# Newton–Schulz kernel: A transposed by Vector-engine blocks and SBUF-to-SBUF DMA, fp32 product in place of the split float32r one, and statistics interleaved with the polynomial work

A Trainium2 kernel in raw Bass, reviewed for correctness before it was run.

## The reference

~~~python
import numpy as np
import jax
import jax.numpy as jnp
def _softmax(x, axis=-1):
    return jax.nn.softmax(x, axis=axis)
def _gelu(x):
    return jax.nn.gelu(x, approximate=True)
def _silu(x):
    return jax.nn.silu(x)
def _sigmoid(x):
    return jax.nn.sigmoid(x)
def _layernorm(x, axis=-1, eps=1e-5):
    m = jnp.mean(x, axis=axis, keepdims=True)
    v = jnp.var(x, axis=axis, keepdims=True)
    return (x - m) / jnp.sqrt(v + eps)
def _scatter_add(tgt, idx, src, axis=0):
    return tgt.at[idx].add(src)
def _segment_sum(src, seg, n):
    return jax.ops.segment_sum(src, seg, n)
kernel_name = 'mk_conv_preact_d1_conv_nchw32_8ea0cf'
def setup_inputs(seed: int = 0):
    np.random.seed(seed)
    _w = jnp.asarray
    def _rec_inputs():
        import jax
        import jax.numpy as jnp
        _gk = jax.random.key(seed)
        x = 0.007807 + 0.1251 * jax.random.normal(jax.random.fold_in(_gk, 1), (32, 32, 128, 128), jnp.float32)
        return x
    x = _rec_inputs()
    def _L0_conv_setup():
        import jax, jax.numpy as jnp
        import numpy as np
        NUM_ITER = 5
        B_S, C, N_C = (32, 32, 128)
        key = jax.random.key(seed)
        X = jax.random.normal(key, (B_S, C, N_C, N_C), dtype=jnp.float32)
        A = jnp.einsum('bcij,bckj->bcik', X, X) / N_C
        A = A + 0.001 * jnp.eye(N_C, dtype=jnp.float32)
        return {'A': A}
    _L0_conv_all = _L0_conv_setup()
    _L0_conv_in = {k: v for k, v in _L0_conv_all.items() if k in ()}
    del _L0_conv_all
    return {
        "x": x,
    }
def reference(x):
    import jax
    import jax.numpy as jnp
    def _L0_conv_ref(A):
        import jax, jax.numpy as jnp
        import numpy as np
        NUM_ITER = 5
        B_S, C, N_C = (32, 32, 128)
        b_s, c, n_c, _ = A.shape
        A2 = A.reshape(b_s * c, n_c, n_c)
        normA = jnp.sqrt(jnp.sum(A2 * A2, axis=(1, 2)))
        Y = A2 / normA[:, None, None]
        I = jnp.eye(n_c, dtype=A.dtype)[None]
        Z = jnp.broadcast_to(I, A2.shape)
        for _ in range(NUM_ITER):
            T = 0.5 * (3.0 * I - jnp.matmul(Z, Y))
            Y = jnp.matmul(Y, T)
            Z = jnp.matmul(T, Z)
        sA = Y * jnp.sqrt(normA)[:, None, None]
        return sA.reshape(b_s, c, n_c, n_c)
    def _gn(v, G=16, eps=1e-5):
        B_, C_, H_, W_ = v.shape
        g = v.reshape(B_, G, C_ // G, H_, W_)
        m = jnp.mean(g, axis=(2, 3, 4), keepdims=True)
        s = jnp.var(g, axis=(2, 3, 4), keepdims=True)
        return ((g - m) / jnp.sqrt(s + eps)).reshape(v.shape)
    def _ln_c(v, eps=1e-6):
        m = jnp.mean(v, axis=1, keepdims=True)
        s = jnp.var(v, axis=1, keepdims=True)
        return (v - m) / jnp.sqrt(s + eps)
    def _ln_t(v, eps=1e-5):
        m = jnp.mean(v, axis=-1, keepdims=True)
        s = jnp.var(v, axis=-1, keepdims=True)
        return (v - m) / jnp.sqrt(s + eps)
    def _to_tokens(v):
        B_, C_, H_, W_ = v.shape
        return v.reshape(B_, C_, H_ * W_).transpose(0, 2, 1)
    def _from_tokens(t, like):
        B_, C_, H_, W_ = like.shape
        return t.transpose(0, 2, 1).reshape(B_, C_, H_, W_)
    x = x + _L0_conv_ref(_gn(x))
    return x
_drawn_inputs = setup_inputs
def setup_inputs(seed=0):
    import zlib
    import numpy as np
    out = dict(_drawn_inputs(seed))
    spreads = {}
    factors = {}
    for name, (base, spread) in spreads.items():
        noise = np.random.default_rng([zlib.crc32(name.encode()), seed]).standard_normal(out[name].shape)
        drawn = base * np.exp(spread * noise) if base else spread * noise
        out[name] = jnp.asarray(drawn.astype(out[name].dtype))
    for name, factor in factors.items():
        out[name] = (out[name] * factor).astype(out[name].dtype)
    return out
~~~

## The kernel before

This version passed the check below.

~~~python
from contextlib import ExitStack
import concourse.bass as bass
from concourse import mybir
F32 = mybir.dt.float32
F32R = mybir.dt.float32r
ALU = mybir.AluOpType
ACT = mybir.ActivationFunctionType
AX_X = mybir.AxisListType.X
N = 128
BATCH_MATS = 4
BATCHES = 4
STEP_MATS = BATCH_MATS * BATCHES
GROUP_MATS = 2
GROUPS = STEP_MATS // GROUP_MATS
GN_EPS = 1e-5
BN = 6
P1, P0 = -4.5, 3.375
H1, H0 = -8.625, 24.609375
Q_SCALE = 16.0
def newton_schulz_kernel(nc, x, out):
    mats = x.shape[0] * x.shape[1]
    steps = mats // STEP_MATS
    pairs = steps // 2
    assert steps % 2 == 0 and pairs >= 3 and x.shape[2] == x.shape[3] == N
    x_dram = x.rearrange("b c i j -> (b c) i j").rearrange("(k h m) i j -> k h i m j", h=2, m=STEP_MATS)
    out_dram = out.rearrange("b c i j -> (b c) i j").rearrange("(k h m) i j -> k h i m j", h=2, m=STEP_MATS)
    with ExitStack() as ctx:
        def sb(name, shape, dt=F32):
            return ctx.enter_context(nc.sbuf_tensor(name, shape, dt))
        def sem(name):
            return ctx.enter_context(nc.semaphore(name))
        x_sb = sb("x_sb", [N, 2, STEP_MATS, N])
        a_n = sb("a_n", [N, STEP_MATS, N])
        a_t = sb("a_t", [N, STEP_MATS, N])
        g1 = sb("g1", [N, STEP_MATS, N])
        h1 = sb("h1", [N, STEP_MATS, N])
        p_n = sb("p_n", [N, STEP_MATS, N])
        p_t = sb("p_t", [N, STEP_MATS, N])
        z_n = sb("z_n", [N, STEP_MATS, N])
        wy_t = sb("wy_t", [N, STEP_MATS, 2, N])
        w_n = sb("w_n", [N, STEP_MATS, N])
        g2 = sb("g2", [N, STEP_MATS, N])
        h2 = sb("h2", [N, STEP_MATS, N])
        q_n = sb("q_n", [N, STEP_MATS, N])
        vy_t = sb("vy_t", [N, STEP_MATS, 2, N])
        t5_n = g2
        q_hi, q_lo = sb("q_hi", [N, STEP_MATS, N], F32R), sb("q_lo", [N, STEP_MATS, N], F32R)
        wy_hi, wy_lo = sb("wy_hi", [N, STEP_MATS, 2, N], F32R), sb("wy_lo", [N, STEP_MATS, 2, N], F32R)
        eye = sb("eye", [N, BATCH_MATS, N])
        eye_p0 = sb("eye_p0", [N, BATCH_MATS, N])
        eye_h0 = sb("eye_h0", [N, BATCH_MATS, N])
        eye_15 = sb("eye_15", [N, BATCH_MATS, N])
        mean_w = sb("mean_w", [N, N])
        sum_w = sb("sum_w", [N, N])
        stats = sb("stats", [N, STEP_MATS, BN])
        mean_sum = sb("mean_sum", [N, GROUPS])
        mean = sb("mean", [N, GROUPS])
        dev = sb("dev", [N, GROUPS, 4])
        dev_sq = sb("dev_sq", [N, GROUPS, 4])
        sq_part = sb("sq_part", [N, GROUPS, 4])
        sq_row = sb("sq_row", [N, STEP_MATS])
        var_eps = sb("var_eps", [N, GROUPS])
        group_sq = sb("group_sq", [N, GROUPS])
        roots_sq = sb("roots_sq", [N, STEP_MATS + GROUPS])
        roots_0 = sb("roots_0", [N, STEP_MATS + GROUPS])
        roots_inv = sb("roots_inv", [N, STEP_MATS + GROUPS])
        roots_quot = sb("roots_quot", [N, STEP_MATS + GROUPS])
        roots_2x = sb("roots_2x", [N, STEP_MATS + GROUPS])
        half_inv = sb("half_inv", [N, STEP_MATS])
        a_scale = sb("a_scale", [N, STEP_MATS])
        fourth_0 = sb("fourth_0", [N, STEP_MATS])
        fourth_inv = sb("fourth_inv", [N, STEP_MATS])
        fourth_quot = sb("fourth_quot", [N, STEP_MATS])
        fourth_sum = sb("fourth_sum", [N, STEP_MATS])
        out_scale = sb("out_scale", [N, 2, STEP_MATS])
        bank = [ctx.enter_context(nc.psum_tensor(f"bank{i}", [N, BATCH_MATS, N], F32)) for i in range(8)]
        extra = [bank[BATCHES + b % 3] for b in range(BATCHES)]
        mean_ps = bank[7][:, 1, 0:GROUPS]
        sq_ps = bank[7][:, 0, 0:STEP_MATS]
        x_loaded = [sem("x_loaded_even"), sem("x_loaded_odd")]
        out_stored = [sem("out_stored_even"), sem("out_stored_odd")]
        consts_ready, eye_zeroed, eye_ready = sem("consts_ready"), sem("eye_zeroed"), sem("eye_ready")
        at_ps, at_ready = sem("at_ps"), sem("at_ready")
        aa_ps, p1_ready = sem("aa_ps"), sem("p1_ready")
        pt1_ps, pt1_ready = sem("pt1_ps"), sem("pt1_ready")
        pp1_ps, z_ready = sem("pp1_ps"), sem("z_ready")
        y2t_ps, y2t_ready = sem("y2t_ps"), sem("y2t_ready")
        w2_ps, w_ready = sem("w2_ps"), sem("w_ready")
        wt_ps, wt_ready = sem("wt_ps"), sem("wt_ready")
        ww_ps, p2_ready = sem("ww_ps"), sem("p2_ready")
        pt2_ps, pt2_ready = sem("pt2_ps"), sem("pt2_ready")
        pp2_ps, q_ready = sem("pp2_ps"), sem("q_ready")
        wy_hi_ready, wy_lo_ready = sem("wy_hi_ready"), sem("wy_lo_ready")
        q_hi_ready, q_lo_ready = sem("q_hi_ready"), sem("q_lo_ready")
        vy_ps, vy_ready = sem("vy_ps"), sem("vy_ready")
        w4_ps, t5_ready = sem("w4_ps"), sem("t5_ready")
        y5_ps, out_ready = sem("y5_ps"), sem("out_ready")
        g1_scaled, h1_scaled, g1_ready, h1_ready = sem("g1_scaled"), sem("h1_scaled"), sem("g1_ready"), sem("h1_ready")
        gh2_ready = sem("gh2_ready")
        a_ready = sem("a_ready")
        stats_done, mean_summed, mean_ps_ready, mean_ready = (
            sem("stats_done"), sem("mean_summed"), sem("mean_ps_ready"), sem("mean_ready"))
        small = sem("small")
        sq_summed, sq_ps_ready = sem("sq_summed"), sem("sq_ps_ready")
        roots_in, roots_out = sem("roots_in"), sem("roots_out")
        norm_ready, fourth_out = sem("norm_ready"), sem("fourth_out")
        def mm(b):
            return range(b * BATCH_MATS, (b + 1) * BATCH_MATS)
        def bs(b):
            return slice(b * BATCH_MATS, (b + 1) * BATCH_MATS)
        def batches_done(k, h, b):
            return k * (2 * BATCHES) + (h * BATCHES + b + 1)
        def steps_done(k, h):
            return k * 2 + (h + 1)
        def before(k, h):
            if h == 1:
                return k, 0
            return None if isinstance(k, int) and k == 0 else (k - 1, 1)
        def after(k, h):
            if h == 0:
                return k, 1
            return None if isinstance(k, int) and k == pairs - 1 else (k + 1, 0)
        def all_steps(eng, step):
            for h in range(2):
                step(0, h)
            with eng.Fori(1, pairs - 1) as k:
                for h in range(2):
                    step(k, h)
            for h in range(2):
                step(pairs - 1, h)
        block = ctx.enter_context(nc.Block())
        @block.sync
        def _(sp):
            def load(k, h):
                for b in range(BATCHES):
                    sp.dma_start(x_sb[:, h, bs(b)], x_dram[k, h, :, bs(b)]).then_inc(x_loaded[h], 16)
            for h in range(2):
                load(0, h)
            def step(k, h):
                for b in range(BATCHES):
                    sp.wait_ge(out_ready, batches_done(k, h, b))
                    sp.dma_start(out_dram[k, h, :, bs(b)], x_sb[:, h, bs(b)]).then_inc(out_stored[h], 16)
                if not (isinstance(k, int) and k == pairs - 1):
                    sp.wait_ge(out_stored[h], k * (16 * BATCHES) + 16 * BATCHES)
                    load(k + 1, h)
            all_steps(sp, step)
            for h in range(2):
                sp.wait_ge(out_stored[h], 16 * BATCHES * pairs)
        @block.gpsimd
        def _(pool):
            nc.gpsimd.memset(eye[:], 0.0).then_inc(eye_zeroed, 1)
            pool.wait_ge(eye_zeroed, 1)
            nc.gpsimd.affine_select(out=eye[:], in_=eye[:], compare_op=ALU.not_equal, fill=1.0, base=0,
                                    pattern=[[0, BATCH_MATS], [-1, N]], channel_multiplier=1).then_inc(eye_ready, 1)
            pool.wait_ge(consts_ready, 5)
            def poly_terms(k, h):
                for b in range(BATCHES):
                    done = batches_done(k, h, b)
                    pool.wait_ge(g1_scaled, done)
                    nc.gpsimd.tensor_tensor(g1[:, bs(b)], g1[:, bs(b)], eye_p0[:], ALU.add).then_inc(g1_ready, 1)
                    pool.wait_ge(h1_scaled, done)
                    nc.gpsimd.tensor_tensor(h1[:, bs(b)], h1[:, bs(b)], eye_h0[:], ALU.add).then_inc(h1_ready, 1)
            poly_terms(0, 0)
            def tails(k, h, full, head, needs, dst, ready):
                for b in range(BATCHES):
                    pool.wait_ge(needs, batches_done(k, h, b))
                    nc.gpsimd.tensor_tensor(dst(b), full(b), head(b), ALU.subtract).then_inc(ready, 1)
            def step(k, h):
                tails(k, h, lambda b: wy_t[:, bs(b)], lambda b: wy_hi[:, bs(b)].bitcast(F32), wy_hi_ready,
                      lambda b: wy_lo[:, bs(b)], wy_lo_ready)
                tails(k, h, lambda b: q_n[:, bs(b)], lambda b: q_hi[:, bs(b)].bitcast(F32), q_hi_ready,
                      lambda b: q_lo[:, bs(b)], q_lo_ready)
                if after(k, h):
                    poly_terms(*after(k, h))
            all_steps(pool, step)
        @block.scalar
        def _(act):
            def roots(k, h):
                done = steps_done(k, h)
                act.wait_ge(roots_in, done)
                nc.scalar.activation(roots_0[:], roots_sq[:], ACT.Sqrt).then_inc(roots_out, 1)
            def fourth_roots(k, h):
                act.wait_ge(norm_ready, steps_done(k, h))
                nc.scalar.activation(fourth_0[:], roots_2x[:, 0:STEP_MATS], ACT.Sqrt, scale=0.5).then_inc(fourth_out, 1)
            def copies(k, h, src_ps, dst, ready, scale=1.0):
                for b in range(BATCHES):
                    act.wait_ge(src_ps, batches_done(k, h, b))
                    nc.scalar.activation(dst(b), bank[b][:], ACT.Copy, scale=scale).then_inc(ready, 1)
            def heads(k, h, src, needs, dst, ready):
                for b in range(BATCHES):
                    act.wait_ge(needs, batches_done(k, h, b))
                    nc.scalar.activation(dst(b), src(b), ACT.Copy).then_inc(ready, 1)
            def poly_multiples(k, h):
                prev = before(k, h)
                for b in range(BATCHES):
                    act.wait_ge(a_ready, batches_done(k, h, b))
                    if prev:
                        act.wait_ge(p1_ready, batches_done(*prev, b))
                    nc.scalar.activation(g1[:, bs(b)], a_n[:, bs(b)], ACT.Copy, scale=P1).then_inc(g1_scaled, 1)
                    if prev:
                        act.wait_ge(z_ready, batches_done(*prev, b))
                    nc.scalar.activation(h1[:, bs(b)], a_n[:, bs(b)], ACT.Copy, scale=H1).then_inc(h1_scaled, 1)
            def step(k, h):
                copies(k, h, at_ps, lambda b: a_t[:, bs(b)], at_ready)
                copies(k, h, pt1_ps, lambda b: p_t[:, bs(b)], pt1_ready)
                copies(k, h, y2t_ps, lambda b: wy_t[:, bs(b), 1], y2t_ready)
                copies(k, h, w2_ps, lambda b: w_n[:, bs(b)], w_ready, 1.0 / Q_SCALE ** 2)
                copies(k, h, wt_ps, lambda b: wy_t[:, bs(b), 0], wt_ready)
                heads(k, h, lambda b: wy_t[:, bs(b)], wt_ready, lambda b: wy_hi[:, bs(b)], wy_hi_ready)
                copies(k, h, pt2_ps, lambda b: p_t[:, bs(b)], pt2_ready)
                heads(k, h, lambda b: q_n[:, bs(b)], q_ready, lambda b: q_hi[:, bs(b)], q_hi_ready)
                if after(k, h):
                    roots(*after(k, h))
                    fourth_roots(*after(k, h))
                for b in range(BATCHES):
                    act.wait_ge(vy_ps, batches_done(k, h, b))
                    for i, ps in enumerate((bank[b], extra[b])):
                        m0 = b * BATCH_MATS + 2 * i
                        nc.scalar.activation(vy_t[:, m0:m0 + 2].rearrange("p m c j -> p (m c) j"), ps[:],
                                             ACT.Copy).then_inc(vy_ready, 1)
                if after(k, h):
                    poly_multiples(*after(k, h))
            roots(0, 0)
            fourth_roots(0, 0)
            poly_multiples(0, 0)
            all_steps(act, step)
        @block.vector
        def _(dve):
            nc.vector.memset(mean_w[:], 1.0 / (4 * N)).then_inc(consts_ready, 1)
            nc.vector.memset(sum_w[:], 1.0).then_inc(consts_ready, 1)
            dve.wait_ge(eye_ready, 1)
            for tile, value in ((eye_p0, P0), (eye_h0, H0), (eye_15, 1.5)):
                nc.vector.tensor_scalar(tile[:], eye[:], value, None, ALU.mult).then_inc(consts_ready, 1)
            dve.wait_ge(consts_ready, 5)
            SMALLS = 14
            def statistics(k, h):
                dve.wait_ge(x_loaded[h], k * (16 * BATCHES) + 16 * BATCHES)
                for m in range(STEP_MATS):
                    nc.vector.bn_stats(stats[:, m], x_sb[:, h, m]).then_inc(stats_done, 1)
                dve.wait_ge(stats_done, k * (2 * STEP_MATS) + (h + 1) * STEP_MATS)
                parts = stats[:].rearrange("p (g c) (r s) -> p g (c r) s", c=GROUP_MATS, s=3)
                nc.vector.tensor_reduce(mean_sum[:], parts[:, :, :, 1], AX_X, ALU.add).then_inc(mean_summed, 1)
            def squares(k, h):
                base = k * (2 * SMALLS) + h * SMALLS
                parts = stats[:].rearrange("p (g c) (r s) -> p g (c r) s", c=GROUP_MATS, s=3)
                dve.wait_ge(mean_ps_ready, steps_done(k, h))
                nc.vector.tensor_copy(mean[:], mean_ps).then_inc(mean_ready, 1)
                dve.wait_ge(mean_ready, steps_done(k, h))
                nc.vector.tensor_tensor(dev[:], parts[:, :, :, 1],
                                        mean[:].unsqueeze(2).broadcast_to([N, GROUPS, 4]), ALU.subtract).then_inc(small, 1)
                dve.wait_ge(small, base + 1)
                nc.vector.scalar_tensor_tensor(dev_sq[:], dev[:], float(N // 2), dev[:], ALU.mult, ALU.mult).then_inc(small, 1)
                dve.wait_ge(small, base + 2)
                nc.vector.tensor_tensor(sq_part[:], parts[:, :, :, 2], dev_sq[:], ALU.add).then_inc(small, 1)
                dve.wait_ge(small, base + 3)
                nc.vector.tensor_reduce(sq_row[:], sq_part[:].rearrange("p g (c r) -> p (g c) r", r=2),
                                        AX_X, ALU.add).then_inc(sq_summed, 1)
            def scales(k, h):
                base = k * (2 * SMALLS) + h * SMALLS
                norms, rstd = slice(0, STEP_MATS), slice(STEP_MATS, STEP_MATS + GROUPS)
                by_group = sq_ps.rearrange("p (g c) -> p g c", c=GROUP_MATS)
                def of_mats(tile_ap):
                    return tile_ap.rearrange("p (g c) -> p g c", c=GROUP_MATS)
                def spread(tile_ap):
                    return tile_ap.unsqueeze(2).broadcast_to([N, GROUPS, GROUP_MATS])
                dve.wait_ge(sq_ps_ready, steps_done(k, h))
                nc.vector.tensor_reduce(group_sq[:], by_group, AX_X, ALU.add).then_inc(small, 1)
                dve.wait_ge(small, base + 4)
                nc.vector.tensor_scalar(var_eps[:], group_sq[:], 1.0 / (GROUP_MATS * N * N), GN_EPS,
                                        ALU.mult, ALU.add).then_inc(small, 1)
                dve.wait_ge(small, base + 5)
                nc.vector.reciprocal(roots_sq[:, rstd], var_eps[:]).then_inc(small, 1)
                dve.wait_ge(small, base + 6)
                nc.vector.tensor_tensor(of_mats(roots_sq[:, norms]), by_group, spread(roots_sq[:, rstd]),
                                        ALU.mult).then_inc(roots_in, 1)
                dve.wait_ge(roots_out, steps_done(k, h))
                nc.vector.reciprocal(roots_inv[:], roots_0[:]).then_inc(small, 1)
                dve.wait_ge(small, base + 7)
                nc.vector.tensor_tensor(roots_quot[:], roots_sq[:], roots_inv[:], ALU.mult).then_inc(small, 1)
                dve.wait_ge(small, base + 8)
                nc.vector.tensor_tensor(roots_2x[:], roots_quot[:], roots_0[:], ALU.add).then_inc(norm_ready, 1)
                dve.wait_ge(norm_ready, steps_done(k, h))
                nc.vector.reciprocal(half_inv[:], roots_2x[:, norms]).then_inc(small, 1)
                dve.wait_ge(small, base + 9)
                nc.vector.tensor_tensor(of_mats(a_scale[:]), of_mats(half_inv[:]), spread(roots_2x[:, rstd]),
                                        ALU.mult).then_inc(small, 1)
                dve.wait_ge(fourth_out, steps_done(k, h))
                nc.vector.reciprocal(fourth_inv[:], fourth_0[:]).then_inc(small, 1)
                dve.wait_ge(small, base + 11)
                nc.vector.scalar_tensor_tensor(fourth_quot[:], roots_2x[:, norms], 0.5, fourth_inv[:],
                                               ALU.mult, ALU.mult).then_inc(small, 1)
                dve.wait_ge(small, base + 12)
                nc.vector.tensor_tensor(fourth_sum[:], fourth_quot[:], fourth_0[:], ALU.add).then_inc(small, 1)
                dve.wait_ge(small, base + 13)
                nc.vector.tensor_scalar(out_scale[:, h], fourth_sum[:], 0.5 / Q_SCALE ** 2, None, ALU.mult).then_inc(small, 1)
            def make_a(k, h):
                dve.wait_ge(small, k * (2 * SMALLS) + (h + 1) * SMALLS)
                for m in range(STEP_MATS):
                    g = m // GROUP_MATS
                    ins = nc.vector.tensor_scalar(a_n[:, m], x_sb[:, h, m], mean[:, g:g + 1], a_scale[:, m:m + 1],
                                                  ALU.subtract, ALU.mult)
                    if m % BATCH_MATS == BATCH_MATS - 1:
                        ins.then_inc(a_ready, 1)
            def step(k, h):
                for b in range(BATCHES):
                    dve.wait_ge(g1_ready, batches_done(k, h, b))
                    dve.wait_ge(aa_ps, batches_done(k, h, b))
                    nc.vector.tensor_tensor(p_n[:, bs(b)], bank[b][:], g1[:, bs(b)], ALU.add).then_inc(p1_ready, 1)
                for b in range(BATCHES):
                    dve.wait_ge(h1_ready, batches_done(k, h, b))
                    dve.wait_ge(pp1_ps, batches_done(k, h, b))
                    nc.vector.tensor_tensor(z_n[:, bs(b)], bank[b][:], h1[:, bs(b)], ALU.add).then_inc(z_ready, 1)
                if after(k, h):
                    statistics(*after(k, h))
                for b in range(BATCHES):
                    dve.wait_ge(w_ready, batches_done(k, h, b))
                    nc.vector.scalar_tensor_tensor(g2[:, bs(b)], w_n[:, bs(b)], P1, eye_p0[:], ALU.mult, ALU.add).then_inc(gh2_ready, 1)
                    nc.vector.scalar_tensor_tensor(h2[:, bs(b)], w_n[:, bs(b)], H1, eye_h0[:], ALU.mult, ALU.add).then_inc(gh2_ready, 1)
                if after(k, h):
                    squares(*after(k, h))
                for b in range(BATCHES):
                    dve.wait_ge(gh2_ready, k * (4 * BATCHES) + 2 * (h + 1) * BATCHES)
                    dve.wait_ge(ww_ps, batches_done(k, h, b))
                    nc.vector.tensor_tensor(p_n[:, bs(b)], bank[b][:], g2[:, bs(b)], ALU.add).then_inc(p2_ready, 1)
                for b in range(BATCHES):
                    dve.wait_ge(pp2_ps, batches_done(k, h, b))
                    nc.vector.tensor_tensor(q_n[:, bs(b)], bank[b][:], h2[:, bs(b)], ALU.add).then_inc(q_ready, 1)
                if after(k, h):
                    scales(*after(k, h))
                    make_a(*after(k, h))
                for b in range(BATCHES):
                    dve.wait_ge(w4_ps, batches_done(k, h, b))
                    nc.vector.scalar_tensor_tensor(t5_n[:, bs(b)], bank[b][:], -0.5 / Q_SCALE ** 2, eye_15[:],
                                                   ALU.mult, ALU.add).then_inc(t5_ready, 1)
                for b in range(BATCHES):
                    dve.wait_ge(y5_ps, batches_done(k, h, b))
                    for i, m in enumerate(mm(b)):
                        ins = nc.vector.scalar_tensor_tensor(x_sb[:, h, m], bank[b][:, i], out_scale[:, h, m:m + 1],
                                                             x_sb[:, h, m], ALU.mult, ALU.add)
                    ins.then_inc(out_ready, 1)
            statistics(0, 0)
            squares(0, 0)
            scales(0, 0)
            make_a(0, 0)
            all_steps(dve, step)
        @block.tensor
        def _(pe):
            def mean_product(k, h):
                pe.wait_ge(mean_summed, steps_done(k, h))
                nc.tensor.matmul(mean_ps, mean_w[:], mean_sum[:], start=True, stop=True).then_inc(mean_ps_ready, 1)
            def sq_product(k, h):
                pe.wait_ge(sq_summed, steps_done(k, h))
                nc.tensor.matmul(sq_ps, sum_w[:], sq_row[:], start=True, stop=True).then_inc(sq_ps_ready, 1)
            def transposes(k, h, src, needs, signals):
                for b in range(BATCHES):
                    pe.wait_ge(needs, batches_done(k, h, b))
                    for i, m in enumerate(mm(b)):
                        ins = nc.tensor.transpose(bank[b][:, i], src[:, m], eye[:, 0])
                    ins.then_inc(signals, 1)
            def products(k, h, lhs_t, rhs, needs, signals):
                for b in range(BATCHES):
                    pe.wait_ge(needs, batches_done(k, h, b))
                    for i, m in enumerate(mm(b)):
                        ins = nc.tensor.matmul(bank[b][:, i], lhs_t(m), rhs(m), start=True, stop=True)
                    ins.then_inc(signals, 1)
            def step(k, h):
                prev, nxt = before(k, h), after(k, h)
                for b in range(BATCHES):
                    pe.wait_ge(a_ready, batches_done(k, h, b))
                    if prev:
                        pe.wait_ge(out_ready, batches_done(*prev, b))
                    for i, m in enumerate(mm(b)):
                        ins = nc.tensor.transpose(bank[b][:, i], a_n[:, m], eye[:, 0])
                    ins.then_inc(at_ps, 1)
                products(k, h, lambda m: a_t[:, m], lambda m: a_n[:, m], at_ready, aa_ps)
                transposes(k, h, p_n, p1_ready, pt1_ps)
                products(k, h, lambda m: p_t[:, m], lambda m: p_n[:, m], pt1_ready, pp1_ps)
                products(k, h, lambda m: z_n[:, m], lambda m: a_t[:, m], z_ready, y2t_ps)
                products(k, h, lambda m: wy_t[:, m, 1], lambda m: z_n[:, m], y2t_ready, w2_ps)
                transposes(k, h, w_n, w_ready, wt_ps)
                if nxt:
                    mean_product(*nxt)
                products(k, h, lambda m: wy_t[:, m, 0], lambda m: w_n[:, m], wt_ready, ww_ps)
                transposes(k, h, p_n, p2_ready, pt2_ps)
                if nxt:
                    sq_product(*nxt)
                products(k, h, lambda m: p_t[:, m], lambda m: p_n[:, m], pt2_ready, pp2_ps)
                for b in range(BATCHES):
                    pe.wait_ge(q_lo_ready, batches_done(k, h, b))
                    if b >= 3:
                        pe.wait_ge(vy_ready, k * (4 * BATCHES) + 2 * (h * BATCHES + b - 2))
                    for i, m in enumerate(mm(b)):
                        ps = (bank[b], extra[b])[i // 2]
                        half = (i % 2) * 2
                        nc.tensor.matmul(ps[:, half:half + 2], q_hi[:, m], wy_lo[:, m], start=True, stop=False)
                        nc.tensor.matmul(ps[:, half:half + 2], q_hi[:, m], wy_hi[:, m], start=False, stop=False)
                        ins = nc.tensor.matmul(ps[:, half:half + 2], q_lo[:, m], wy_hi[:, m], start=False, stop=True)
                    ins.then_inc(vy_ps, 1)
                for b in range(BATCHES):
                    pe.wait_ge(vy_ready, k * (4 * BATCHES) + (2 * (h * BATCHES + b) + 2))
                    for i, m in enumerate(mm(b)):
                        ins = nc.tensor.matmul(bank[b][:, i], vy_t[:, m, 0], q_n[:, m], start=True, stop=True)
                    ins.then_inc(w4_ps, 1)
                products(k, h, lambda m: vy_t[:, m, 1], lambda m: t5_n[:, m], t5_ready, y5_ps)
            pe.wait_ge(consts_ready, 2)
            mean_product(0, 0)
            sq_product(0, 0)
            pe.wait_ge(eye_ready, 1)
            all_steps(pe, step)
_INS = ['x']
_OUTS = [((32, 32, 128, 128), 'float32')]
def kernel(**inputs):
    import numpy as _np
    import concourse.bacc as _bacc
    from concourse import mybir as _mybir
    from concourse.bass_utils import run_bass_kernel_spmd as _run
    nc = _bacc.Bacc("TRN2", target_bir_lowering=False, num_devices=1)
    arrays, args = {}, []
    for name in _INS:
        a = _np.ascontiguousarray(inputs[name])
        arrays[f"in_{name}_dram"] = a
        args.append(nc.dram_tensor(f"in_{name}_dram", a.shape, _mybir.dt.from_np(a.dtype), kind="ExternalInput").ap())
    for i, (shape, dtype) in enumerate(_OUTS):
        dt = _mybir.dt.from_np(_np.dtype(dtype))
        args.append(nc.dram_tensor(f"out_{i}_dram", shape, dt, kind="ExternalOutput").ap())
    newton_schulz_kernel(nc, *args)
    r = _run(nc, [arrays], core_ids=[0])
    got = tuple(r.results[0][f"out_{i}_dram"] for i in range(len(_OUTS)))
    return got[0]
~~~

## The change

The change takes the transpose of A off TensorE and ScalarE. VectorE transposes 32×32 squares of each pair of matrices, and sixteen SBUF-to-SBUF DMAs put the squares in their transposed places while the previous step is still finishing. The hi/lo float32r product becomes one fp32 matmul over `wy_t`, which removes four large buffers and the ScalarE and GpSimd work that filled them. The chain of small statistics instructions for the next step is cut into single pieces and spread between the large VectorE instructions, with TensorE's two statistics products moved to match.

~~~diff
--- before.py
+++ after.py
@@ -1,9 +1,8 @@
 from contextlib import ExitStack
 import concourse.bass as bass
 from concourse import mybir
 F32 = mybir.dt.float32
-F32R = mybir.dt.float32r
 ALU = mybir.AluOpType
 ACT = mybir.ActivationFunctionType
 AX_X = mybir.AxisListType.X
 N = 128
@@ -12,8 +11,11 @@
 STEP_MATS = BATCH_MATS * BATCHES
 GROUP_MATS = 2
 GROUPS = STEP_MATS // GROUP_MATS
 GN_EPS = 1e-5
+SQUARE = 32
+SQUARES = N // SQUARE
+PAIR = 2
 BN = 6
 P1, P0 = -4.5, 3.375
 H1, H0 = -8.625, 24.609375
 Q_SCALE = 16.0
@@ -30,9 +32,10 @@
         def sem(name):
             return ctx.enter_context(nc.semaphore(name))
         x_sb = sb("x_sb", [N, 2, STEP_MATS, N])
         a_n = sb("a_n", [N, STEP_MATS, N])
-        a_t = sb("a_t", [N, STEP_MATS, N])
+        a_blocks = sb("a_blocks", [N, STEP_MATS // PAIR, SQUARES, SQUARE, PAIR])
+        a_t_pairs = sb("a_t_pairs", [N, STEP_MATS // PAIR, N, PAIR])
         g1 = sb("g1", [N, STEP_MATS, N])
         h1 = sb("h1", [N, STEP_MATS, N])
         p_n = sb("p_n", [N, STEP_MATS, N])
         p_t = sb("p_t", [N, STEP_MATS, N])
@@ -43,10 +46,8 @@
         h2 = sb("h2", [N, STEP_MATS, N])
         q_n = sb("q_n", [N, STEP_MATS, N])
         vy_t = sb("vy_t", [N, STEP_MATS, 2, N])
         t5_n = g2
-        q_hi, q_lo = sb("q_hi", [N, STEP_MATS, N], F32R), sb("q_lo", [N, STEP_MATS, N], F32R)
-        wy_hi, wy_lo = sb("wy_hi", [N, STEP_MATS, 2, N], F32R), sb("wy_lo", [N, STEP_MATS, 2, N], F32R)
         eye = sb("eye", [N, BATCH_MATS, N])
         eye_p0 = sb("eye_p0", [N, BATCH_MATS, N])
         eye_h0 = sb("eye_h0", [N, BATCH_MATS, N])
         eye_15 = sb("eye_15", [N, BATCH_MATS, N])
@@ -79,9 +80,9 @@
         sq_ps = bank[7][:, 0, 0:STEP_MATS]
         x_loaded = [sem("x_loaded_even"), sem("x_loaded_odd")]
         out_stored = [sem("out_stored_even"), sem("out_stored_odd")]
         consts_ready, eye_zeroed, eye_ready = sem("consts_ready"), sem("eye_zeroed"), sem("eye_ready")
-        at_ps, at_ready = sem("at_ps"), sem("at_ready")
+        blocks_ready, at_loaded = sem("blocks_ready"), [sem("at_loaded_even"), sem("at_loaded_odd")]
         aa_ps, p1_ready = sem("aa_ps"), sem("p1_ready")
         pt1_ps, pt1_ready = sem("pt1_ps"), sem("pt1_ready")
         pp1_ps, z_ready = sem("pp1_ps"), sem("z_ready")
         y2t_ps, y2t_ready = sem("y2t_ps"), sem("y2t_ready")
@@ -89,18 +90,15 @@
         wt_ps, wt_ready = sem("wt_ps"), sem("wt_ready")
         ww_ps, p2_ready = sem("ww_ps"), sem("p2_ready")
         pt2_ps, pt2_ready = sem("pt2_ps"), sem("pt2_ready")
         pp2_ps, q_ready = sem("pp2_ps"), sem("q_ready")
-        wy_hi_ready, wy_lo_ready = sem("wy_hi_ready"), sem("wy_lo_ready")
-        q_hi_ready, q_lo_ready = sem("q_hi_ready"), sem("q_lo_ready")
         vy_ps, vy_ready = sem("vy_ps"), sem("vy_ready")
         w4_ps, t5_ready = sem("w4_ps"), sem("t5_ready")
         y5_ps, out_ready = sem("y5_ps"), sem("out_ready")
         g1_scaled, h1_scaled, g1_ready, h1_ready = sem("g1_scaled"), sem("h1_scaled"), sem("g1_ready"), sem("h1_ready")
-        gh2_ready = sem("gh2_ready")
+        g2_ready, h2_ready = sem("g2_ready"), sem("h2_ready")
         a_ready = sem("a_ready")
-        stats_done, mean_summed, mean_ps_ready, mean_ready = (
-            sem("stats_done"), sem("mean_summed"), sem("mean_ps_ready"), sem("mean_ready"))
+        stats_done, mean_summed, mean_ps_ready = sem("stats_done"), sem("mean_summed"), sem("mean_ps_ready")
         small = sem("small")
         sq_summed, sq_ps_ready = sem("sq_summed"), sem("sq_ps_ready")
         roots_in, roots_out = sem("roots_in"), sem("roots_out")
         norm_ready, fourth_out = sem("norm_ready"), sem("fourth_out")
@@ -135,9 +133,20 @@
                 for b in range(BATCHES):
                     sp.dma_start(x_sb[:, h, bs(b)], x_dram[k, h, :, bs(b)]).then_inc(x_loaded[h], 16)
             for h in range(2):
                 load(0, h)
+            def transpose_a(k, h):
+                sp.wait_ge(blocks_ready, batches_done(k, h, BATCHES - 1))
+                for i in range(SQUARES):
+                    for j in range(SQUARES):
+                        sp.dma_start(a_t_pairs[j * SQUARE:(j + 1) * SQUARE, :, i * SQUARE:(i + 1) * SQUARE, :]
+                                     .rearrange("r g c e -> r g (c e)"),
+                                     a_blocks[i * SQUARE:(i + 1) * SQUARE, :, j].rearrange("r g c e -> r g (c e)")
+                                     ).then_inc(at_loaded[h], 16)
+            transpose_a(0, 0)
             def step(k, h):
+                if after(k, h):
+                    transpose_a(*after(k, h))
                 for b in range(BATCHES):
                     sp.wait_ge(out_ready, batches_done(k, h, b))
                     sp.dma_start(out_dram[k, h, :, bs(b)], x_sb[:, h, bs(b)]).then_inc(out_stored[h], 16)
                 if not (isinstance(k, int) and k == pairs - 1):
@@ -160,17 +169,9 @@
                     nc.gpsimd.tensor_tensor(g1[:, bs(b)], g1[:, bs(b)], eye_p0[:], ALU.add).then_inc(g1_ready, 1)
                     pool.wait_ge(h1_scaled, done)
                     nc.gpsimd.tensor_tensor(h1[:, bs(b)], h1[:, bs(b)], eye_h0[:], ALU.add).then_inc(h1_ready, 1)
             poly_terms(0, 0)
-            def tails(k, h, full, head, needs, dst, ready):
-                for b in range(BATCHES):
-                    pool.wait_ge(needs, batches_done(k, h, b))
-                    nc.gpsimd.tensor_tensor(dst(b), full(b), head(b), ALU.subtract).then_inc(ready, 1)
             def step(k, h):
-                tails(k, h, lambda b: wy_t[:, bs(b)], lambda b: wy_hi[:, bs(b)].bitcast(F32), wy_hi_ready,
-                      lambda b: wy_lo[:, bs(b)], wy_lo_ready)
-                tails(k, h, lambda b: q_n[:, bs(b)], lambda b: q_hi[:, bs(b)].bitcast(F32), q_hi_ready,
-                      lambda b: q_lo[:, bs(b)], q_lo_ready)
                 if after(k, h):
                     poly_terms(*after(k, h))
             all_steps(pool, step)
         @block.scalar
@@ -185,12 +186,8 @@
             def copies(k, h, src_ps, dst, ready, scale=1.0):
                 for b in range(BATCHES):
                     act.wait_ge(src_ps, batches_done(k, h, b))
                     nc.scalar.activation(dst(b), bank[b][:], ACT.Copy, scale=scale).then_inc(ready, 1)
-            def heads(k, h, src, needs, dst, ready):
-                for b in range(BATCHES):
-                    act.wait_ge(needs, batches_done(k, h, b))
-                    nc.scalar.activation(dst(b), src(b), ACT.Copy).then_inc(ready, 1)
             def poly_multiples(k, h):
                 prev = before(k, h)
                 for b in range(BATCHES):
                     act.wait_ge(a_ready, batches_done(k, h, b))
@@ -200,16 +197,13 @@
                     if prev:
                         act.wait_ge(z_ready, batches_done(*prev, b))
                     nc.scalar.activation(h1[:, bs(b)], a_n[:, bs(b)], ACT.Copy, scale=H1).then_inc(h1_scaled, 1)
             def step(k, h):
-                copies(k, h, at_ps, lambda b: a_t[:, bs(b)], at_ready)
                 copies(k, h, pt1_ps, lambda b: p_t[:, bs(b)], pt1_ready)
                 copies(k, h, y2t_ps, lambda b: wy_t[:, bs(b), 1], y2t_ready)
                 copies(k, h, w2_ps, lambda b: w_n[:, bs(b)], w_ready, 1.0 / Q_SCALE ** 2)
                 copies(k, h, wt_ps, lambda b: wy_t[:, bs(b), 0], wt_ready)
-                heads(k, h, lambda b: wy_t[:, bs(b)], wt_ready, lambda b: wy_hi[:, bs(b)], wy_hi_ready)
                 copies(k, h, pt2_ps, lambda b: p_t[:, bs(b)], pt2_ready)
-                heads(k, h, lambda b: q_n[:, bs(b)], q_ready, lambda b: q_hi[:, bs(b)], q_hi_ready)
                 if after(k, h):
                     roots(*after(k, h))
                     fourth_roots(*after(k, h))
                 for b in range(BATCHES):
@@ -231,104 +225,142 @@
             dve.wait_ge(eye_ready, 1)
             for tile, value in ((eye_p0, P0), (eye_h0, H0), (eye_15, 1.5)):
                 nc.vector.tensor_scalar(tile[:], eye[:], value, None, ALU.mult).then_inc(consts_ready, 1)
             dve.wait_ge(consts_ready, 5)
-            SMALLS = 14
+            SMALLS = 15
             def statistics(k, h):
                 dve.wait_ge(x_loaded[h], k * (16 * BATCHES) + 16 * BATCHES)
                 for m in range(STEP_MATS):
                     nc.vector.bn_stats(stats[:, m], x_sb[:, h, m]).then_inc(stats_done, 1)
                 dve.wait_ge(stats_done, k * (2 * STEP_MATS) + (h + 1) * STEP_MATS)
                 parts = stats[:].rearrange("p (g c) (r s) -> p g (c r) s", c=GROUP_MATS, s=3)
                 nc.vector.tensor_reduce(mean_sum[:], parts[:, :, :, 1], AX_X, ALU.add).then_inc(mean_summed, 1)
-            def squares(k, h):
+            def squares(i, k, h):
                 base = k * (2 * SMALLS) + h * SMALLS
                 parts = stats[:].rearrange("p (g c) (r s) -> p g (c r) s", c=GROUP_MATS, s=3)
-                dve.wait_ge(mean_ps_ready, steps_done(k, h))
-                nc.vector.tensor_copy(mean[:], mean_ps).then_inc(mean_ready, 1)
-                dve.wait_ge(mean_ready, steps_done(k, h))
-                nc.vector.tensor_tensor(dev[:], parts[:, :, :, 1],
-                                        mean[:].unsqueeze(2).broadcast_to([N, GROUPS, 4]), ALU.subtract).then_inc(small, 1)
-                dve.wait_ge(small, base + 1)
-                nc.vector.scalar_tensor_tensor(dev_sq[:], dev[:], float(N // 2), dev[:], ALU.mult, ALU.mult).then_inc(small, 1)
-                dve.wait_ge(small, base + 2)
-                nc.vector.tensor_tensor(sq_part[:], parts[:, :, :, 2], dev_sq[:], ALU.add).then_inc(small, 1)
-                dve.wait_ge(small, base + 3)
-                nc.vector.tensor_reduce(sq_row[:], sq_part[:].rearrange("p g (c r) -> p (g c) r", r=2),
-                                        AX_X, ALU.add).then_inc(sq_summed, 1)
-            def scales(k, h):
+                if i == 0:
+                    dve.wait_ge(mean_ps_ready, steps_done(k, h))
+                    nc.vector.tensor_copy(mean[:], mean_ps).then_inc(small, 1)
+                elif i == 1:
+                    dve.wait_ge(small, base + 1)
+                    nc.vector.tensor_tensor(dev[:], parts[:, :, :, 1], mean[:].unsqueeze(2).broadcast_to([N, GROUPS, 4]),
+                                            ALU.subtract).then_inc(small, 1)
+                elif i == 2:
+                    dve.wait_ge(small, base + 2)
+                    nc.vector.scalar_tensor_tensor(dev_sq[:], dev[:], float(N // 2), dev[:], ALU.mult, ALU.mult).then_inc(small, 1)
+                elif i == 3:
+                    dve.wait_ge(small, base + 3)
+                    nc.vector.tensor_tensor(sq_part[:], parts[:, :, :, 2], dev_sq[:], ALU.add).then_inc(small, 1)
+                else:
+                    dve.wait_ge(small, base + 4)
+                    nc.vector.tensor_reduce(sq_row[:], sq_part[:].rearrange("p g (c r) -> p (g c) r", r=2),
+                                            AX_X, ALU.add).then_inc(sq_summed, 1)
+            def scales(i, k, h):
                 base = k * (2 * SMALLS) + h * SMALLS
                 norms, rstd = slice(0, STEP_MATS), slice(STEP_MATS, STEP_MATS + GROUPS)
                 by_group = sq_ps.rearrange("p (g c) -> p g c", c=GROUP_MATS)
                 def of_mats(tile_ap):
                     return tile_ap.rearrange("p (g c) -> p g c", c=GROUP_MATS)
                 def spread(tile_ap):
                     return tile_ap.unsqueeze(2).broadcast_to([N, GROUPS, GROUP_MATS])
-                dve.wait_ge(sq_ps_ready, steps_done(k, h))
-                nc.vector.tensor_reduce(group_sq[:], by_group, AX_X, ALU.add).then_inc(small, 1)
-                dve.wait_ge(small, base + 4)
-                nc.vector.tensor_scalar(var_eps[:], group_sq[:], 1.0 / (GROUP_MATS * N * N), GN_EPS,
-                                        ALU.mult, ALU.add).then_inc(small, 1)
-                dve.wait_ge(small, base + 5)
-                nc.vector.reciprocal(roots_sq[:, rstd], var_eps[:]).then_inc(small, 1)
-                dve.wait_ge(small, base + 6)
-                nc.vector.tensor_tensor(of_mats(roots_sq[:, norms]), by_group, spread(roots_sq[:, rstd]),
-                                        ALU.mult).then_inc(roots_in, 1)
-                dve.wait_ge(roots_out, steps_done(k, h))
-                nc.vector.reciprocal(roots_inv[:], roots_0[:]).then_inc(small, 1)
-                dve.wait_ge(small, base + 7)
-                nc.vector.tensor_tensor(roots_quot[:], roots_sq[:], roots_inv[:], ALU.mult).then_inc(small, 1)
-                dve.wait_ge(small, base + 8)
-                nc.vector.tensor_tensor(roots_2x[:], roots_quot[:], roots_0[:], ALU.add).then_inc(norm_ready, 1)
-                dve.wait_ge(norm_ready, steps_done(k, h))
-                nc.vector.reciprocal(half_inv[:], roots_2x[:, norms]).then_inc(small, 1)
-                dve.wait_ge(small, base + 9)
-                nc.vector.tensor_tensor(of_mats(a_scale[:]), of_mats(half_inv[:]), spread(roots_2x[:, rstd]),
-                                        ALU.mult).then_inc(small, 1)
-                dve.wait_ge(fourth_out, steps_done(k, h))
-                nc.vector.reciprocal(fourth_inv[:], fourth_0[:]).then_inc(small, 1)
-                dve.wait_ge(small, base + 11)
-                nc.vector.scalar_tensor_tensor(fourth_quot[:], roots_2x[:, norms], 0.5, fourth_inv[:],
-                                               ALU.mult, ALU.mult).then_inc(small, 1)
-                dve.wait_ge(small, base + 12)
-                nc.vector.tensor_tensor(fourth_sum[:], fourth_quot[:], fourth_0[:], ALU.add).then_inc(small, 1)
-                dve.wait_ge(small, base + 13)
-                nc.vector.tensor_scalar(out_scale[:, h], fourth_sum[:], 0.5 / Q_SCALE ** 2, None, ALU.mult).then_inc(small, 1)
+                if i == 0:
+                    dve.wait_ge(sq_ps_ready, steps_done(k, h))
+                    nc.vector.tensor_reduce(group_sq[:], by_group, AX_X, ALU.add).then_inc(small, 1)
+                elif i == 1:
+                    dve.wait_ge(small, base + 5)
+                    nc.vector.tensor_scalar(var_eps[:], group_sq[:], 1.0 / (GROUP_MATS * N * N), GN_EPS,
+                                            ALU.mult, ALU.add).then_inc(small, 1)
+                elif i == 2:
+                    dve.wait_ge(small, base + 6)
+                    nc.vector.reciprocal(roots_sq[:, rstd], var_eps[:]).then_inc(small, 1)
+                elif i == 3:
+                    dve.wait_ge(small, base + 7)
+                    nc.vector.tensor_tensor(of_mats(roots_sq[:, norms]), by_group, spread(roots_sq[:, rstd]),
+                                            ALU.mult).then_inc(roots_in, 1)
+                elif i == 4:
+                    dve.wait_ge(roots_out, steps_done(k, h))
+                    nc.vector.reciprocal(roots_inv[:], roots_0[:]).then_inc(small, 1)
+                elif i == 5:
+                    dve.wait_ge(small, base + 8)
+                    nc.vector.tensor_tensor(roots_quot[:], roots_sq[:], roots_inv[:], ALU.mult).then_inc(small, 1)
+                elif i == 6:
+                    dve.wait_ge(small, base + 9)
+                    nc.vector.tensor_tensor(roots_2x[:], roots_quot[:], roots_0[:], ALU.add).then_inc(norm_ready, 1)
+                elif i == 7:
+                    dve.wait_ge(norm_ready, steps_done(k, h))
+                    nc.vector.reciprocal(half_inv[:], roots_2x[:, norms]).then_inc(small, 1)
+                elif i == 8:
+                    dve.wait_ge(small, base + 10)
+                    nc.vector.tensor_tensor(of_mats(a_scale[:]), of_mats(half_inv[:]), spread(roots_2x[:, rstd]),
+                                            ALU.mult).then_inc(small, 1)
+                elif i == 9:
+                    dve.wait_ge(fourth_out, steps_done(k, h))
+                    nc.vector.reciprocal(fourth_inv[:], fourth_0[:]).then_inc(small, 1)
+                elif i == 10:
+                    dve.wait_ge(small, base + 12)
+                    nc.vector.scalar_tensor_tensor(fourth_quot[:], roots_2x[:, norms], 0.5, fourth_inv[:],
+                                                   ALU.mult, ALU.mult).then_inc(small, 1)
+                elif i == 11:
+                    dve.wait_ge(small, base + 13)
+                    nc.vector.tensor_tensor(fourth_sum[:], fourth_quot[:], fourth_0[:], ALU.add).then_inc(small, 1)
+                else:
+                    dve.wait_ge(small, base + 14)
+                    nc.vector.tensor_scalar(out_scale[:, h], fourth_sum[:], 0.5 / Q_SCALE ** 2, None, ALU.mult).then_inc(small, 1)
             def make_a(k, h):
                 dve.wait_ge(small, k * (2 * SMALLS) + (h + 1) * SMALLS)
                 for m in range(STEP_MATS):
                     g = m // GROUP_MATS
                     ins = nc.vector.tensor_scalar(a_n[:, m], x_sb[:, h, m], mean[:, g:g + 1], a_scale[:, m:m + 1],
                                                   ALU.subtract, ALU.mult)
                     if m % BATCH_MATS == BATCH_MATS - 1:
                         ins.then_inc(a_ready, 1)
+                for b in range(BATCHES):
+                    dve.wait_ge(a_ready, batches_done(k, h, b))
+                    for g in range(b * BATCH_MATS // PAIR, (b + 1) * BATCH_MATS // PAIR):
+                        ins = nc.vector.transpose(a_blocks[:, g].rearrange("p j c e -> p e j c"),
+                                                  a_n[:, g * PAIR:(g + 1) * PAIR].rearrange("p e (j c) -> p e j c", c=SQUARE))
+                    ins.then_inc(blocks_ready, 1)
             def step(k, h):
+                nxt = after(k, h)
                 for b in range(BATCHES):
                     dve.wait_ge(g1_ready, batches_done(k, h, b))
                     dve.wait_ge(aa_ps, batches_done(k, h, b))
                     nc.vector.tensor_tensor(p_n[:, bs(b)], bank[b][:], g1[:, bs(b)], ALU.add).then_inc(p1_ready, 1)
                 for b in range(BATCHES):
                     dve.wait_ge(h1_ready, batches_done(k, h, b))
                     dve.wait_ge(pp1_ps, batches_done(k, h, b))
                     nc.vector.tensor_tensor(z_n[:, bs(b)], bank[b][:], h1[:, bs(b)], ALU.add).then_inc(z_ready, 1)
-                if after(k, h):
-                    statistics(*after(k, h))
+                if nxt:
+                    statistics(*nxt)
                 for b in range(BATCHES):
                     dve.wait_ge(w_ready, batches_done(k, h, b))
-                    nc.vector.scalar_tensor_tensor(g2[:, bs(b)], w_n[:, bs(b)], P1, eye_p0[:], ALU.mult, ALU.add).then_inc(gh2_ready, 1)
-                    nc.vector.scalar_tensor_tensor(h2[:, bs(b)], w_n[:, bs(b)], H1, eye_h0[:], ALU.mult, ALU.add).then_inc(gh2_ready, 1)
-                if after(k, h):
-                    squares(*after(k, h))
-                for b in range(BATCHES):
-                    dve.wait_ge(gh2_ready, k * (4 * BATCHES) + 2 * (h + 1) * BATCHES)
+                    nc.vector.scalar_tensor_tensor(g2[:, bs(b)], w_n[:, bs(b)], P1, eye_p0[:], ALU.mult, ALU.add).then_inc(g2_ready, 1)
+                    if nxt and b >= 1:
+                        squares(b - 1, *nxt)
+                if nxt:
+                    squares(3, *nxt)
+                dve.wait_ge(g2_ready, batches_done(k, h, BATCHES - 1))
+                for b in range(BATCHES):
                     dve.wait_ge(ww_ps, batches_done(k, h, b))
                     nc.vector.tensor_tensor(p_n[:, bs(b)], bank[b][:], g2[:, bs(b)], ALU.add).then_inc(p2_ready, 1)
-                for b in range(BATCHES):
+                    if nxt and b == 0:
+                        squares(4, *nxt)
+                    elif nxt and b >= 2:
+                        scales(b - 2, *nxt)
+                for b in range(BATCHES):
+                    nc.vector.scalar_tensor_tensor(h2[:, bs(b)], w_n[:, bs(b)], H1, eye_h0[:], ALU.mult, ALU.add).then_inc(h2_ready, 1)
+                    if nxt:
+                        scales(b + 2, *nxt)
+                for b in range(BATCHES):
+                    dve.wait_ge(h2_ready, batches_done(k, h, b))
                     dve.wait_ge(pp2_ps, batches_done(k, h, b))
                     nc.vector.tensor_tensor(q_n[:, bs(b)], bank[b][:], h2[:, bs(b)], ALU.add).then_inc(q_ready, 1)
-                if after(k, h):
-                    scales(*after(k, h))
-                    make_a(*after(k, h))
+                    if nxt:
+                        scales(b + 6, *nxt)
+                if nxt:
+                    for i in range(10, 13):
+                        scales(i, *nxt)
+                    make_a(*nxt)
                 for b in range(BATCHES):
                     dve.wait_ge(w4_ps, batches_done(k, h, b))
                     nc.vector.scalar_tensor_tensor(t5_n[:, bs(b)], bank[b][:], -0.5 / Q_SCALE ** 2, eye_15[:],
                                                    ALU.mult, ALU.add).then_inc(t5_ready, 1)
@@ -338,10 +370,12 @@
                         ins = nc.vector.scalar_tensor_tensor(x_sb[:, h, m], bank[b][:, i], out_scale[:, h, m:m + 1],
                                                              x_sb[:, h, m], ALU.mult, ALU.add)
                     ins.then_inc(out_ready, 1)
             statistics(0, 0)
-            squares(0, 0)
-            scales(0, 0)
+            for i in range(5):
+                squares(i, 0, 0)
+            for i in range(13):
+                scales(i, 0, 0)
             make_a(0, 0)
             all_steps(dve, step)
         @block.tensor
         def _(pe):
@@ -356,53 +390,55 @@
                     pe.wait_ge(needs, batches_done(k, h, b))
                     for i, m in enumerate(mm(b)):
                         ins = nc.tensor.transpose(bank[b][:, i], src[:, m], eye[:, 0])
                     ins.then_inc(signals, 1)
-            def products(k, h, lhs_t, rhs, needs, signals):
-                for b in range(BATCHES):
+            def products(k, h, lhs_t, rhs, needs, signals, batches=range(BATCHES)):
+                for b in batches:
                     pe.wait_ge(needs, batches_done(k, h, b))
                     for i, m in enumerate(mm(b)):
                         ins = nc.tensor.matmul(bank[b][:, i], lhs_t(m), rhs(m), start=True, stop=True)
                     ins.then_inc(signals, 1)
+            def a_t(m):
+                return a_t_pairs[:, m // PAIR, :, m % PAIR]
             def step(k, h):
                 prev, nxt = before(k, h), after(k, h)
-                for b in range(BATCHES):
-                    pe.wait_ge(a_ready, batches_done(k, h, b))
+                pe.wait_ge(at_loaded[h], k * (16 * SQUARES ** 2) + 16 * SQUARES ** 2)
+                for b in range(BATCHES):
                     if prev:
                         pe.wait_ge(out_ready, batches_done(*prev, b))
                     for i, m in enumerate(mm(b)):
-                        ins = nc.tensor.transpose(bank[b][:, i], a_n[:, m], eye[:, 0])
-                    ins.then_inc(at_ps, 1)
-                products(k, h, lambda m: a_t[:, m], lambda m: a_n[:, m], at_ready, aa_ps)
+                        ins = nc.tensor.matmul(bank[b][:, i], a_t(m), a_n[:, m], start=True, stop=True)
+                    ins.then_inc(aa_ps, 1)
                 transposes(k, h, p_n, p1_ready, pt1_ps)
                 products(k, h, lambda m: p_t[:, m], lambda m: p_n[:, m], pt1_ready, pp1_ps)
-                products(k, h, lambda m: z_n[:, m], lambda m: a_t[:, m], z_ready, y2t_ps)
-                products(k, h, lambda m: wy_t[:, m, 1], lambda m: z_n[:, m], y2t_ready, w2_ps)
-                transposes(k, h, w_n, w_ready, wt_ps)
+                products(k, h, lambda m: z_n[:, m], a_t, z_ready, y2t_ps)
+                products(k, h, lambda m: wy_t[:, m, 1], lambda m: z_n[:, m], y2t_ready, w2_ps, [0, 1])
                 if nxt:
                     mean_product(*nxt)
-                products(k, h, lambda m: wy_t[:, m, 0], lambda m: w_n[:, m], wt_ready, ww_ps)
-                transposes(k, h, p_n, p2_ready, pt2_ps)
+                products(k, h, lambda m: wy_t[:, m, 1], lambda m: z_n[:, m], y2t_ready, w2_ps, [2, 3])
+                transposes(k, h, w_n, w_ready, wt_ps)
+                products(k, h, lambda m: wy_t[:, m, 0], lambda m: w_n[:, m], wt_ready, ww_ps, [0])
                 if nxt:
                     sq_product(*nxt)
+                products(k, h, lambda m: wy_t[:, m, 0], lambda m: w_n[:, m], wt_ready, ww_ps, [1, 2, 3])
+                transposes(k, h, p_n, p2_ready, pt2_ps)
                 products(k, h, lambda m: p_t[:, m], lambda m: p_n[:, m], pt2_ready, pp2_ps)
                 for b in range(BATCHES):
-                    pe.wait_ge(q_lo_ready, batches_done(k, h, b))
+                    pe.wait_ge(q_ready, batches_done(k, h, b))
                     if b >= 3:
                         pe.wait_ge(vy_ready, k * (4 * BATCHES) + 2 * (h * BATCHES + b - 2))
                     for i, m in enumerate(mm(b)):
                         ps = (bank[b], extra[b])[i // 2]
                         half = (i % 2) * 2
-                        nc.tensor.matmul(ps[:, half:half + 2], q_hi[:, m], wy_lo[:, m], start=True, stop=False)
-                        nc.tensor.matmul(ps[:, half:half + 2], q_hi[:, m], wy_hi[:, m], start=False, stop=False)
-                        ins = nc.tensor.matmul(ps[:, half:half + 2], q_lo[:, m], wy_hi[:, m], start=False, stop=True)
+                        ins = nc.tensor.matmul(ps[:, half:half + 2], q_n[:, m], wy_t[:, m], start=True, stop=True)
                     ins.then_inc(vy_ps, 1)
                 for b in range(BATCHES):
                     pe.wait_ge(vy_ready, k * (4 * BATCHES) + (2 * (h * BATCHES + b) + 2))
                     for i, m in enumerate(mm(b)):
                         ins = nc.tensor.matmul(bank[b][:, i], vy_t[:, m, 0], q_n[:, m], start=True, stop=True)
                     ins.then_inc(w4_ps, 1)
                 products(k, h, lambda m: vy_t[:, m, 1], lambda m: t5_n[:, m], t5_ready, y5_ps)
+            assert BATCHES == 4
             pe.wait_ge(consts_ready, 2)
             mean_product(0, 0)
             sq_product(0, 0)
             pe.wait_ge(eye_ready, 1)
~~~

## The check

The check is the build for the chip, then a run in the instruction-level simulator with its race detector on. The run must end, and the outputs must be finite and agree with the reference within bounds. The ways it can end:

A. it passes
B. a data race: two accesses to the same memory (SBUF, PSUM or DRAM) that nothing orders, a PSUM bank conflict among them
C. a semaphore race: a wait that different increments can meet, or an increment or clear that is not ordered with a wait and can change what the wait sees
D. deadlock or hang: instructions wait on each other for ever, whether the build finds the cycle, the simulator stops, or the run times out
E. NaN or inf turns up in an output or on the way
F. wrong values: finite, but they differ from the reference by more than the check allows
G. a read of memory that was never written or still holds another tile's data, or an access out of bounds
H. the build refuses the kernel: no space, an operand or instruction that the hardware rules do not allow, or a check of the builder such as low-precision accumulation
I. the chip stops the program with an error

## The review, before the run

**Layout of the transpose.** The VectorE transpose works on independent 32×32 blocks (the Trainium skill, "VectorE: DVE Perf Modes"). Both operands are viewed as `p e j c` with innermost 32, so every block is one (e, j) square. This gives `a_blocks[32i+r, g, j, c, e] = A[32i+c, 32j+r]`. The DMA sends block (i, j) to partitions `j * SQUARE` and columns `i * SQUARE`, so `a_t_pairs[q, g, p, e] = A[p, q]`, the full transpose. Sixteen DMAs cover all of `a_t_pairs`, so no byte is read unwritten. The merged `(c e)` run is 64 contiguous floats on both sides, and partitions come from dim 0 only. `a_t(m)` reads it with step 2, which is legal for both matmul operands.

**`a_n` into PE.** PE no longer waits on `a_ready`. The order is now `a_ready`, then the VectorE waits in `make_a`, `blocks_ready`, SP, the DMAs, and `at_loaded`. Every link is a wait, so the read is ordered. `a_n` is rewritten only after `aa_ps`, `g1_ready` and `h1_ready` of the current step, which cover PE and ScalarE.

**`a_blocks` reuse.** The rewrite for step s+1 follows VectorE's wait on `aa_ps(s)`. PE signals that only after `at_loaded[h]` shows all of step s's DMAs complete.

**`a_t_pairs` reuse.** The DMAs of s+1 need `blocks_ready(s+1)`. VectorE gets there after `w_ready(s)`, which ScalarE gives after waiting on every `y2t_ps(s)`, the last read of `a_t`. The sixteen concurrent writes are disjoint, though their strided ranges interleave.

**`at_loaded`.** There are 16 DMAs × 16 = 256 per parity per pair, and the wait is `k * 256 + 256`. The full count is needed, so no partial completion can meet it. Two steps never share a semaphore in flight. The final value is 8192.

**`small`.** `squares` gives 4 increments and `scales` gives 11, so `SMALLS = 15` is right. The waits at +1…+4, +5, +6, +7, +8, +9, +10, +12, +13 and +14 each match their producer. The other links go through `mean_ps_ready`, `sq_summed`/`sq_ps_ready`, `roots_in`/`roots_out`, `norm_ready` and `fourth_out`. The schedule runs pieces 0–1, 2–5, 6–9 and 10–12, all thirteen in order.

**Deadlock.**
- `squares(0)` at b=1 needs the mean product, which PE issues after w2 batches 0 and 1. Neither depends on later VectorE work.
- `squares(4)` runs after `ww_ps(0)`, and `sq_product` sits just after ww batch 0. VectorE needs `ww_ps(1)` only after giving `sq_summed`.
- `scales(4)` waits for ScalarE, which must first finish the pt2 copies. Those need only `p2_ready`, all given by then.
- `fourth_roots` needs `scales(6)`, which needs `pp2_ps(0)`; the pt2 copies precede it on ScalarE.
- SP reaches `transpose_a` of the next step before the stores. `blocks_ready` for it comes before VectorE's t5 and y5 work and needs no store of this step. The x load it depends on was issued a step earlier.

**Other buffers.** `h2` is now made later from `w_n`. ScalarE's next write of `w_n` depends on later VectorE signals, so it stays behind. PE now reads `wy_t` and `q_n` directly. It has already waited on `y2t_ready`, `wt_ready` and `q_ready`. Overwrites follow `vy_ps` for `wy_t` and `w4_ps` for `q_n`.

**PSUM.** `bank[b]` still waits for `out_ready(*prev, b)`. Bank 4's second use in a step still waits on `vy_ready`. Bank 7 keeps its order: mean read, `sq_summed`, square product, `scales(0)` and `scales(3)`, then the next step's mean product. Each product there is a single start/stop matmul, so clearing written-bits loses nothing.

**Numerics and space.** The vy product is plain fp32 with 256 columns, at least as accurate as the split. About 48 KiB per partition of split buffers go and 8 KiB net is added.

**Least trust.** `nc.vector.transpose` with fp32 and a stepped, three-free-dimension output, together with the interleaved DMA destinations. The instruction may have an operand rule not visible in the code, or the detector may judge ranges coarsely. Three free dimensions and unchanged dtype give no concrete objection.

Chances: A 82%, B 5%, C 1%, D 2%, E 0.5%, F 3%, G 0.5%, H 5.5%, I 0.5%.

Forecast: A.

## The result

The version passed the check.

## Why

The pass rules out a detected race, a hang, a refused build and wrong values in the simulated run. Which line carries each of these is a reading of the code.

**Transpose.** The 32×32 transposes give `a_blocks[32i+r, g, j, c, e] = A[32i+c, 32j+r]`. Each DMA reads partitions `i * SQUARE:(i + 1) * SQUARE` at square `j`. It writes partitions `j * SQUARE:(j + 1) * SQUARE` at columns `i * SQUARE:(i + 1) * SQUARE`. Hence `a_t_pairs[q, g, p, e] = A[p, q]`, with all 16 squares covered. Using `i` for the destination partitions and `j` for its columns would leave the off-diagonal squares in place and give wrong values (not run).

**Into TensorE.** The old wait on `a_ready` is gone from TensorE. A chain replaces it: `a_ready` is waited on by VectorE in `make_a`, `blocks_ready` by the sync engine, and `at_loaded[h]` by TensorE. The last wait is `k * (16 * SQUARES ** 2) + 16 * SQUARES ** 2`, which is 256k + 256, the total of 16 DMAs at 16 each. No partial arrival meets it. A wait for only 16 of the 256 could pass with most squares still in flight (not run).

**Reuse.** `a_blocks` is rewritten for the next step only after VectorE waits on `aa_ps`, which TensorE gives after all DMAs of this step. `a_t_pairs` is rewritten after the next `blocks_ready`. VectorE reaches that after `w_ready`, and ScalarE gives `w_ready` only after waiting on all four `y2t_ps`. That product is the last reader of `a_t`.

**Place of `sq_product`.** In TensorE's code it stands after the `ww_ps` product of batch 0, before batches 1 to 3 and before the `p2_ready` transposes. In VectorE's code `squares(4, *nxt)` follows the `p2_ready` add of batch 0, and `scales(0)` follows the add of batch 2.

- One place earlier, ahead of ww batch 0, TensorE would wait for `sq_summed`. VectorE gives that only after its wait on `ww_ps` batch 0, so both would stop.
- In its old place, after those transposes, TensorE would wait for `p2_ready` batch 3. VectorE would stand in `scales(0)`, before the add of batch 3, waiting for `sq_ps_ready`. Both would stop again.

Neither variant was run. The chosen place lies between the two.

**`scales(4)`.** It waits for `roots_out`. ScalarE reaches `roots` after its four `pt2_ps` copies, which need all four `p2_ready`. VectorE runs piece 4 in the `h2` loop, after all four adds.

**`small`.** Moving `mean` onto this semaphore adds one increment: 4 from `squares` and 11 from `scales`, so `SMALLS = 15`. Every wait on `small` from the old version rose by one against its base, and the wait on `mean_ready` became a wait for `base + 1`. Had `SMALLS` stayed 14, the bases would fall one further behind at each step, and later waits could pass before their producers finished (not run).

**The single product.** TensorE reads `q_n` and `wy_t` directly, after `q_ready`, `wt_ready` and `y2t_ready`. ScalarE overwrites `wy_t` after waiting on all `vy_ps`; VectorE overwrites `q_n` after `w4_ps`. The product is one start/stop matmul, so no partial sum depends on the written-bits.

**Not settled.** The result is one verdict for the whole change. It gives no error size and no timing, so neither the accuracy of the fp32 product against the split one nor any gain in speed is shown.

## On a chip

The pass leaves open whether the chip's fp32 `nc.vector.transpose`, with its output stepped by `PAIR`, places each 32×32 square as the simulator does. The Trainium skill, "VectorE: DVE Perf Modes", confirms the 32×32 blocks but its measured case is bf16, and no chip run is shown. The speed of the sixteen SBUF-to-SBUF DMAs is likewise unmeasured.

## The review in hindsight

The forecast was right. Three pieces of work decided it. The index derivation ended in `a_t_pairs[q, g, p, e] = A[p, q]`. The count `k * 256 + 256` matched sixteen DMAs at 16 each. The deadlock list placed `squares(4)`, `sq_product` and `scales(4)` in code order on each engine.

The review also saw that removing TensorE's wait on `a_ready` needed a replacement chain, and named every link of it.

It put its largest doubts on the fp32 transpose operand and on the interleaved DMA destinations. The build accepted the first and the race detector accepted the second. Keeping some chance on B and H was reasonable, since neither could be settled from the kernel's code alone.

No real flaw stands out. On `sq_product` it showed that the chosen place works but not where the room ends. Its old place would have deadlocked against `scales(0)` in the new VectorE order.

## What to carry to other kernels

When a chain of small instructions is spread between the waits of a large loop, list for each piece the last signal its engine has given before it, and check that the other engine needs no later one to answer. Moving a piece on one engine usually limits where its partner may stand on the other. When one instruction is moved onto a counted semaphore, recount the total per step and every later wait. When DMAs share a semaphore, wait for the sum of all their increments, because a lower value does not tell which bytes have landed. Check also that no later DMA on that semaphore can be in flight while the counted ones still are, because its early increments could fill the count.
